# A change to a kernel

A Trainium2 kernel in Tile for eight cores. Each change is traced through the code before it is run; then its result is given, and at the end why.

## The inputs

From the reference program:

~~~python
kernel_name = 'mk_xattn_ffn_d1_seqx_r8_7d4d0a'
~~~

The reference program's inputs, by name, type and shape, before any split over the cores:

~~~text
x: bfloat16 [32, 128, 128]
ctx_1024: bfloat16 [32, 128, 128]
L0_xattn_W_qkv: bfloat16 [128, 3072]
L0_xattn_W_out: bfloat16 [1024, 128]
L0_xattn_b_out: bfloat16 [128]
L0_ffn_Wg: bfloat16 [16, 128]
L0_ffn_bg: bfloat16 [16]
L0_ffn_Wgu: bfloat16 [16, 128, 256]
L0_ffn_bgu: bfloat16 [16, 256]
L0_ffn_Wd: bfloat16 [16, 128, 128]
L0_ffn_bd: bfloat16 [16, 128]
~~~

## The kernel

This version passes the check below.

~~~python
import concourse.bass as bass
from concourse import mybir
from concourse.libnrt import CoreAddress, get_dma_mask_from_physical, logical_to_physical_core_id
F32 = mybir.dt.float32
BF = mybir.dt.bfloat16
FH = mybir.dt.float16
ACT = mybir.ActivationFunctionType
ALU = mybir.AluOpType
AX = mybir.AxisListType
ENG = mybir.EngineType
B8 = ("core_a", "core_b", "hbm")
NB, NH, NE, T = 4, 16, 16, 512
NSEL = 4
CLIP_V = (0, 6, 11)
TORD = (0, 1)
PAIRS = (4, 7, 9, 12)
DVE_H = (8, 10, 13, 15)
SAFE_LO, SAFE_HI = 1e-16, 1e16
GMAX = 11.914 / (1.0 + 2.718281828459045 ** -11.914)
def input_shard_spec():
    return {"x": (B8, None, None), "ctx_1024": (B8, None, None)}
def kernel(tc, ins, outs):
    nc = tc.nc
    x, ctx = ins["x"], ins["ctx_1024"]
    out = outs[0]
    V, S, P, G = nc.vector, nc.scalar, nc.tensor, nc.gpsimd
    with tc.sbuf_pool(name="const", bufs=1) as cp, tc.sbuf_pool(name="work", bufs=3) as wp, \
            tc.sbuf_pool(name="slow", bufs=1) as fp, \
            tc.tile_pool(name="ps", bufs=1, space=bass.MemoryType.PSUM) as pp, \
            tc.manual_schedule(engines={ENG.PE, ENG.Activation, ENG.DVE, ENG.Pool}):
        def bank(dt=F32):
            return pp.tile([128, 512 if dt == F32 else 1024], dt, tag="bk", name="bk", bufs=6)
        def half():
            return bank(FH)
        x2t = [pp.tile([128, 4, 128], F32, name=f"x2t{k}") for k in range(2)]
        x2p = [x2t[b % 2][:, b // 2] for b in range(NB)]
        xt = cp.tile([128, NB, 128], BF, name="xt")
        ct = cp.tile([128, NB, 128], BF, name="ct")
        xc = cp.tile([128, NB, 128], BF, name="xc")
        wqkv = cp.tile([128, 3072], BF, name="wqkv")
        wout = cp.tile([128, 8, 128], BF, name="wout")
        wgu = cp.tile([128, NE, 256], BF, name="wgu")
        wd = cp.tile([128, NE, 128], BF, name="wd")
        sm = cp.tile([16, 128 + 256], BF, name="sm")
        bd = cp.tile([128, 128], BF, name="bd")
        brow = cp.tile([128, 128 + 16], BF, name="brow")
        wb = fp.tile([128, 6144], BF, tag="wqf", name="wb")[:, 0:4096].rearrange("p (e f) -> p e f", e=NE)
        wgu2 = cp.tile([128, NE, 256], FH, name="wgu2")
        bgs = cp.tile([16, 256], FH, name="bgs")
        bgc = cp.tile([16, 1], BF, name="bgc")
        wg0 = cp.tile([16, 1], F32, name="wg0")
        wgd = cp.tile([16, 128], F32, name="wgd")
        whl = cp.tile([16, 2, 128], FH, name="whl")
        xn2 = cp.tile([128, NB, 128], FH, name="xn2")
        W = ins["L0_xattn_W_qkv"]
        S.preload_act_table_set("natural_log_exp_and_others")
        idh = cp.tile([128, 128], FH, name="idh")
        idb = cp.tile([128, 128], BF, name="idb")
        one0 = cp.tile([128, 128], BF, name="one0")
        epsr = cp.tile([128, 1], F32, name="epsr")
        v = cp.tile([128, NB, NH, 65], FH, name="v")
        sel = cp.tile([128, NSEL, 128], FH, name="sel")
        cwT = cp.tile([128, T], FH, name="cwT")
        wz = cp.tile([128, T], BF, name="wz")
        V.memset(wz[:], 0.0)
        V.memset(idh[:], 0.0)
        V.memset(epsr[:], 1e-5)
        V.memset(brow[:], 0.0)
        V.memset(bd[:], 0.0)
        V.memset(one0[:], 0.0)
        V.memset(one0[0:1], 1.0)
        onec = cp.tile([128, 1], BF, name="onec")
        nc.sync.dma_start(out=xc[:], in_=x[:, :, :].rearrange("b p d -> (b p) d").rearrange("(p j) d -> p j d", j=NB))
        S.dma_start(out=ct[:], in_=ctx[:, :, :].rearrange("b p d -> (b p) d").rearrange("(p j) d -> p j d", j=NB))
        nc.sync.dma_start(out=wqkv[:, 1024:2048], in_=W[:, 1024:2048])
        S.dma_start(out=wqkv[:, 2048:3072], in_=W[:, 2048:3072])
        nc.sync.dma_start(out=wqkv[:, 0:1024], in_=W[:, 0:1024])
        nc.sync.dma_start(out=xt[:], in_=x[:, :, :].rearrange("b p d -> p b d"))
        nc.sync.dma_start(out=wout[:], in_=ins["L0_xattn_W_out"][:, :].rearrange("(c p) d -> p c d", p=128))
        nc.sync.dma_start(out=sm[:, 0:128], in_=ins["L0_ffn_Wg"][:, :])
        nc.sync.dma_start(out=sm[:, 128:384], in_=ins["L0_ffn_bgu"][:, :])
        nc.sync.dma_start(out=brow[0:1, 0:128], in_=ins["L0_xattn_b_out"][:].unsqueeze(0))
        nc.sync.dma_start(out=brow[0:1, 128:144], in_=ins["L0_ffn_bg"][:].unsqueeze(0))
        nc.sync.dma_start(out=bd[0:16], in_=ins["L0_ffn_bd"][:, :])
        nc.sync.dma_start(out=bgc[:], in_=ins["L0_ffn_bg"][:].unsqueeze(1))
        nc.sync.dma_start(out=wgu[:], in_=ins["L0_ffn_Wgu"][:, :, :].rearrange("e h f -> h e f"))
        nc.sync.dma_start(out=wb, in_=ins["L0_ffn_Wgu"][:, 0, :].unsqueeze(0).to_broadcast([128, NE, 256]))
        nc.sync.dma_start(out=wd[:], in_=ins["L0_ffn_Wd"][:, :, :].rearrange("e f h -> f e h"))
        G.affine_select(out=idh[:], in_=idh[:], pattern=[[-1, 128]], compare_op=ALU.not_equal,
                        fill=1.0, base=0, channel_multiplier=1)
        V.tensor_copy(idb[:], idh[:])
        G.memset(onec[:], 1.0)
        G.memset(v[:, :, :, 64:65], 1.0)
        pw = bank()
        for i in range(5):
            P.matmul(pw[:], wz[:, 0:128], wz[:], start=True, stop=True)
        xl = [xc[:, b] for b in range(NB)]
        xl2 = x2p
        rsall = cp.tile([128, 2, NB], F32, name="rsall")
        mvall = cp.tile([128, 2, NB, 2], F32, name="mvall")
        def ln_stats(src, bs, k):
            st = wp.tile([128, NB, 6], F32, name="st")
            for b in bs:
                V.bn_stats(out=st[:, b], in_=src[b])
            for b in bs:
                V.bn_aggr(out=mvall[:, k, b], in_=st[:, b])
        def ln_rstd(bs, k):
            s = slice(bs[0], bs[-1] + 1)
            lv = wp.tile([128, NB], F32, name="lv")
            S.activation(lv[:, s], mvall[:, k, s, 1], ACT.Ln, bias=epsr[:])
            S.activation(rsall[:, k, s], lv[:, s], ACT.Exp, scale=-0.5)
        def ln_apply(dst, src, b, k, eng):
            eng.tensor_scalar(out=dst[:, b, k:128], in0=src[b][:, k:128], scalar1=mvall[:, k, b, 0:1], scalar2=rsall[:, k, b:b + 1],
                              op0=ALU.subtract, op1=ALU.mult)
        xn = cp.tile([128, NB, 128], FH, name="xn")
        cT = cp.tile([128, T], BF, name="cT")
        xnT = cp.tile([128, T], FH, name="xnT")
        kT = cp.tile([128, 8, T], FH, name="kT")
        qT = cp.tile([128, 8, T], FH, name="qT")
        def cp_to(eng, o, i):
            if eng == "A":
                S.copy(o, i)
            else:
                V.tensor_copy(o, i)
        def proj(kind, j, eng):
            for i in range(len(eng)):
                p = bank()
                if kind == "v":
                    P.matmul(p[:], cT[:, j * 128:(j + 1) * 128], wqkv[:, 2048 + i * 512:2048 + (i + 1) * 512], start=True, stop=True)
                    cp_to(eng[i], v[:, j, i * 8:i * 8 + 8, 0:64], p[:].rearrange("p (h d) -> p h d", d=64))
                    continue
                dst, base, rhs = (kT, 1024, cT) if kind == "k" else (qT, 0, xnT)
                P.matmul(p[:], wqkv[:, base + (j + i) * 128:base + (j + i + 1) * 128], rhs[:], start=True, stop=True)
                cp_to(eng[i], dst[:, j + i], p[:])
        ln_stats(xl, [0, 1], 0)
        ln_rstd([0, 1], 0)
        p = bank(BF)
        for b in range(NB):
            P.transpose(p[:, b * 128:(b + 1) * 128], ct[:, b], idb[:])
        S.copy(cT[:].rearrange("d (p j) -> d p j", j=NB), p[:, 0:T].rearrange("d (j p) -> d p j", j=NB))
        ln_stats(xl, [2, 3], 0)
        ln_rstd([2, 3], 0)
        for w in (512, 128, 128):
            P.matmul(pw[:, 0:w], wz[:, 0:128], wz[:, 0:w], start=True, stop=True)
        ln_apply(xn, xl, 0, 0, V)
        ln_apply(xn, xl, 1, 0, V)
        ln_apply(xn, xl, 2, 0, V)
        ln_apply(xn, xl, 3, 0, V)
        px = [bank(FH), bank(FH)]
        xv = xnT[:].rearrange("d (p j) -> d p j", j=NB)
        proj("k", 0, "A")
        for b in range(2):
            P.transpose(px[0][:, b * 128:(b + 1) * 128], xn[:, b], idh[:])
        V.tensor_copy(xv[:, :, 0:2], px[0][:, 0:256].rearrange("d (j p) -> d p j", j=2))
        proj("k", 1, "A")
        for b in range(2, 4):
            P.transpose(px[1][:, (b - 2) * 128:(b - 1) * 128], xn[:, b], idh[:])
        V.tensor_copy(xv[:, :, 2:4], px[1][:, 0:256].rearrange("d (j p) -> d p j", j=2))
        proj("k", 2, "AV")
        proj("q", 0, "VA")
        proj("v", 0, "AV")
        proj("q", 2, "VA")
        proj("k", 4, "AV")
        proj("q", 4, "VA")
        G.memset(cwT[:], 0.0)
        G.memset(sel[:], 0.0)
        G.affine_select(out=sel[:], in_=sel[:], pattern=[[-1, NSEL], [0, 128]], compare_op=ALU.not_equal,
                        fill=1.0, base=0, channel_multiplier=1)
        bdh = cp.tile([128, 128], FH, name="bdh")
        G.memset(xn2[:, :, 0:1], 1.0)
        G.tensor_copy(wg0[:], sm[:, 0:1])
        G.tensor_scalar(out=wgd[:], in0=sm[:, 0:128], scalar1=wg0[:], scalar2=None, op0=ALU.subtract)
        G.tensor_copy(wgd[:, 0:1], bgc[:])
        G.tensor_copy(whl[:, 0], wgd[:])
        G.tensor_tensor(out=whl[:, 1], in0=wgd[:], in1=whl[:, 0], op=ALU.subtract)
        G.tensor_copy(bgs[:, 0:256:2], sm[:, 128:384:2])
        G.tensor_scalar(out=bgs[:, 1:256:2], in0=sm[:, 129:384:2], scalar1=1.0, scalar2=None, op0=ALU.add)
        for e in range(0, NE, 2):
            G.tensor_tensor(out=wgu2[:, e:e + 2], in0=wgu[:, e:e + 2], in1=wb[:, e:e + 2], op=ALU.subtract)
        nc.sync.dma_start(out=wgu2[0:1], in_=bgs[:])
        rcall = cp.tile([128, NB, NH], F32, name="rcall")
        pd, et, ot, oTt, pot, ptt, pl = {}, {}, {}, {}, {}, {}, {}
        def hb(n):
            return n % 2, n // 2
        def rcv(n, a):
            hf, b = hb(n)
            return rcall[:, b, hf * 8 + a * 4:hf * 8 + a * 4 + 4]
        def dots(n):
            hf, b = hb(n)
            bs = slice(b * 128, (b + 1) * 128)
            pd[n] = [bank(), bank()]
            for i in range(8):
                r = slice((i % 2) * 64, (i % 2) * 64 + 64)
                j = hf * 4 + i // 2
                P.matmul(pd[n][i % 2][:, (i // 2) * 128:(i // 2 + 1) * 128], kT[r, j, bs], qT[r, j, bs], start=True, stop=True)
        def expo(n):
            et[n] = [wp.tile([128, 4, 128], BF, name=f"e{a}") for a in range(2)]
            for a in range(2):
                S.activation(et[n][a][:].rearrange("p h q -> p (h q)"), pd[n][a][:], ACT.Exp, scale=0.125)
        def av(n, a):
            hf, b = hb(n)
            pot[n, a] = bank()
            for i in range(4):
                P.matmul(pot[n, a][:, i * 65:i * 65 + 65], et[n][a][:, i], v[:, b, hf * 8 + 2 * i + a], start=True, stop=True)
        def pov(n, a):
            return pot[n, a][:, 0:260].rearrange("p (h d) -> p h d", d=65)
        def rec(n, a):
            V.reciprocal(rcv(n, a), pov(n, a)[:, :, 64])
        def norm(n, a):
            if a == 0:
                ot[n] = wp.tile([128, 4, 2, 64], FH, name="o")
            V.tensor_tensor(out=ot[n][:, :, a], in0=pov(n, a)[:, :, 0:64], in1=rcv(n, a).unsqueeze(2).to_broadcast([128, 4, 64]), op=ALU.mult)
        def tr(n):
            of = ot[n][:].rearrange("p h a d -> p (h a d)")
            ptt[n] = half()
            for j in range(4):
                P.transpose(ptt[n][:, j * 128:(j + 1) * 128], of[:, j * 128:(j + 1) * 128], idh[:])
        def oev(n, eng):
            oTt[n] = wp.tile([128, 4, 128], FH, name="oT")
            cp_to(eng, oTt[n][:].rearrange("p j q -> p (j q)"), ptt[n][:, 0:512])
        def outp(n):
            hf, b = hb(n)
            for j in range(4):
                P.matmul(x2p[b], oTt[n][:, j], wout[:, hf * 4 + j], start=False, stop=False, skip_group_check=True)
        xn2T = cp.tile([128, T], FH, name="xn2T")
        wgh = cp.tile([128, 2, 16], FH, name="wgh")
        m8 = cp.tile([128, NB, 8], F32, name="m8")
        mid = cp.tile([128, NB], F32, name="mid")
        lg = cp.tile([128, NB, 16], F32, name="lg")
        mk = cp.tile([128, NB, 16], F32, name="mk")
        cw = cp.tile([128, NB, 16], FH, name="cw")
        def prep():
            pb = bank(FH)
            for k in range(2):
                P.transpose(pb[:, k * 16:k * 16 + 16], whl[:, k], idh[0:16, 0:16])
            V.tensor_copy(wgh[:].rearrange("p k e -> p (k e)"), pb[:, 0:32])
        def x2init():
            G.tensor_scalar(out=bdh[:], in0=bd[:], scalar1=1.702, scalar2=None, op0=ALU.mult)
            for b in range(NB):
                P.matmul(x2p[b], idb[:], xt[:, b], start=(b < 2), stop=False, skip_group_check=True)
                P.matmul(x2p[b], one0[:], brow[:, 0:128], start=False, stop=False, skip_group_check=True)
            P.matmul(x2t[0][:, 2], wz[:, 0:128], wz[:, 0:128], start=False, stop=False, skip_group_check=True)
        def warm(k):
            for i in range(k):
                P.matmul(x2t[0][:, 2], wz[:, 0:128], wz[:, 0:128], start=False, stop=False, skip_group_check=True)
        def warmb(k):
            w = bank()
            for i in range(k):
                P.matmul(w[:, 0:128], wz[:, 0:128], wz[:, 0:128], start=True, stop=True)
        def xn2tr(b):
            ptt["x", b] = half()
            P.transpose(ptt["x", b][:, 0:128], xn2[:, b], idh[:])
        def xn2ev(b, eng="V"):
            cp_to(eng, xn2T[:, b * 128:(b + 1) * 128], ptt["x", b][:, 0:128])
        def logits(b):
            pl[b] = bank()
            P.matmul(pl[b][:, 0:16], xn2T[:, b * 128:(b + 1) * 128], wgh[:, 0], start=True, stop=False)
            P.matmul(pl[b][:, 0:16], xn2T[:, b * 128:(b + 1) * 128], wgh[:, 1], start=False, stop=True)
        ls = cp.tile([128, NB, 16], F32, name="ls")
        def top2(b, copy=True):
            V.max(out=m8[:, b], in_=pl[b][:, 0:16])
            if copy:
                V.tensor_copy(ls[:, b], pl[b][:, 0:16])
        def route(b):
            m = [m8[:, b, k:k + 1].to_broadcast([128, 16]) for k in range(2)]
            G.tensor_tensor(out=lg[:, b], in0=ls[:, b], in1=m[0], op=ALU.subtract)
            G.tensor_tensor(out=ls[:, b], in0=ls[:, b], in1=m[1], op=ALU.subtract)
            G.tensor_scalar(out=mk[:, b], in0=ls[:, b], scalar1=0.0, scalar2=None, op0=ALU.is_ge)
            G.tensor_tensor(out=lg[:, b], in0=lg[:, b], in1=ls[:, b], op=ALU.add)
        def route_v(b):
            L = pl[b][:, 0:16]
            V.tensor_tensor(out=mid[:, b:b + 1], in0=m8[:, b, 0:1], in1=m8[:, b, 1:2], op=ALU.add)
            V.tensor_scalar(out=mk[:, b], in0=L, scalar1=m8[:, b, 1:2], scalar2=None, op0=ALU.is_ge)
            V.tensor_scalar(out=lg[:, b], in0=L, scalar1=2.0, scalar2=mid[:, b:b + 1], op0=ALU.mult, op1=ALU.subtract)
        good = cp.tile([128, 68], BF, name="good")
        chk = cp.tile([128, 68], BF, name="chk")
        flg = cp.tile([1, 1], mybir.dt.int32, name="flg")
        def goodness(o, w, src):
            G.tensor_scalar(out=good[:, o:o + w], in0=src, scalar1=SAFE_LO, scalar2=None, op0=ALU.is_ge)
            G.tensor_scalar(out=chk[:, o:o + w], in0=src, scalar1=SAFE_HI, scalar2=None, op0=ALU.is_le)
        extra = {-2: [("k", 6, "AV"), ("q", 6, "VA"), ("v", 1, "AV")], -1: [("v", 2, "AV"), ("v", 3, "VA")]}
        for n in range(-2, 6):
            if n + 2 < 8:
                dots(n + 2)
                expo(n + 2)
            if n in (3, 5):
                ln_rstd([(n - 3) // 2], 1)
            for kind, j, eng in extra.get(n, []):
                proj(kind, j, eng)
            if n == -1:
                x2init()
            if 0 <= n + 1 < 8:
                for a in range(2):
                    av(n + 1, a)
                rec(n + 1, 0)
                rec(n + 1, 1)
            if 0 <= n:
                tr(n)
                oev(n, "V" if n in (3, 5) else "A")
            if 0 <= n + 1 < 8:
                norm(n + 1, 0)
                norm(n + 1, 1)
            if 0 <= n - 1:
                outp(n - 1)
            if n == 0:
                prep()
            if n == 4:
                xn2tr(0)
                xn2ev(0)
            if n == 5:
                logits(0)
            if n == 3:
                ln_apply(xn2, xl2, 0, 1, V)
            if n in (2, 4):
                ln_stats(xl2, [(n - 2) // 2], 1)
        av(7, 0)
        av(7, 1)
        outp(5)
        warmb(4)
        tr(6)
        oev(6, "A")
        rec(7, 0)
        rec(7, 1)
        norm(7, 0)
        norm(7, 1)
        tr(7)
        st = wp.tile([128, NB, 6], F32, name="st")
        V.bn_stats(out=st[:, 2], in_=x2p[2])
        outp(6)
        V.bn_aggr(out=mvall[:, 1, 2], in_=st[:, 2])
        ln_rstd([2], 1)
        oev(7, "V")
        goodness(0, 64, rcall[:].rearrange("p b h -> p (b h)"))
        warmb(4)
        outp(7)
        top2(0)
        ln_apply(xn2, xl2, 2, 1, V)
        route(0)
        V.bn_stats(out=st[:, 3], in_=x2p[3])
        xn2tr(2)
        xn2ev(2, "A")
        warmb(5)
        V.bn_aggr(out=mvall[:, 1, 3], in_=st[:, 3])
        ln_rstd([3], 1)
        ln_apply(xn2, xl2, 1, 1, V)
        logits(2)
        top2(2)
        xn2tr(1)
        warmb(4)
        xn2ev(1, "A")
        S.preload_act_table_set("silu_and_others")
        ln_apply(xn2, xl2, 3, 1, V)
        xn2tr(3)
        route(2)
        logits(1)
        warmb(4)
        xn2ev(3)
        top2(1, False)
        route_v(1)
        goodness(64, 4, rsall[:, 1])
        G.tensor_tensor(out=good[:], in0=chk[:], in1=good[:], op=ALU.mult)
        logits(3)
        pgs, ss, us, ht, pcs, scs, rs = {}, {}, {}, {}, {}, {}, {}
        def paired(i):
            return i in PAIRS or i - 1 in PAIRS
        def slot(d, i, dt, name, bufs):
            if i in d:
                return d[i]
            if not paired(i):
                d[i] = wp.tile([128, T], dt, name=name, bufs=bufs)[:]
            else:
                k = i if i in PAIRS else i - 1
                t = wp.tile([128, 2, T], dt, name=name + "2", bufs=min(bufs, 4))
                d[k], d[k + 1], d["p", k] = t[:, 0], t[:, 1], t[:].rearrange("p k t -> p (k t)")
            return d[i]
        def gu(i, then=None):
            pgs[i] = [bank()]
            if then is not None:
                pcs[then] = bank()[:]
            pgs[i].append(bank())
            for k in range(2):
                P.matmul(pgs[i][k][:], wgu2[:, i, k:256:2], xn2T[:], start=True, stop=True)
        def silu(i):
            S.activation(slot(ss, i, BF, "s", 4), pgs[i][0][:], ACT.Silu, scale=1.702)
        def relu(i):
            if i not in CLIP_V:
                S.copy(slot(rs, i, FH, "r", 3), pgs[i][1][:])
        def up_clip(i):
            V.tensor_scalar(out=slot(us, i, BF, "u", 6), in0=pgs[i][1][:], scalar1=8.0, scalar2=-6.0, op0=ALU.min, op1=ALU.max)
        def selmm(i):
            if i < NSEL:
                if i not in pcs:
                    pcs[i] = bank()[:]
                P.matmul(pcs[i], sel[:, i], cwT[:], start=True, stop=True)
        def cwspread():
            for e in range(NSEL, NE):
                if paired(e):
                    if e in PAIRS:
                        pcb = cp.tile([128, 2, T], FH, name=f"pcb{e}")
                        pcs["p", e] = pcb[:].rearrange("p k t -> p (k t)")
                    pcs[e] = pcb[:, int(e not in PAIRS)]
                else:
                    pcs[e] = cp.tile([128, T], FH, name=f"pcb{e}")[:]
                nc.sync.dma_start(out=pcs[e], in_=cwT[e:e + 1].unsqueeze(1).to_broadcast([1, 128, T]))
        late = []
        def flush():
            while late:
                m = late.pop()
                V.tensor_tensor(out=ht[m][:], in0=scs[m], in1=us[m], op=ALU.mult)
        def pre(i):
            slot(scs, i, BF, "sc", 6)
            V.tensor_scalar(out=ss[i], in0=ss[i], scalar1=GMAX, scalar2=None, op0=ALU.min)
            if i not in CLIP_V:
                V.tensor_scalar(out=slot(us, i, BF, "u", 6), in0=rs[i], scalar1=8.0, scalar2=-6.0, op0=ALU.min, op1=ALU.max)
            G.tensor_tensor(out=scs[i], in0=ss[i], in1=us[i], op=ALU.mult)
        def dve(i):
            if i in PAIRS:
                return
            if i in TORD:
                ht[i] = wp.tile([128, T], BF, name="h", bufs=8)
                V.tensor_tensor(out=ht[i][:], in0=scs[i], in1=pcs[i], op=ALU.mult)
                return
            k = ("p", i - 1) if paired(i) else i
            slot(us, i, BF, "u", 6)
            slot(scs, i, BF, "sc", 6)
            for m in ((i - 1, i) if paired(i) else (i,)):
                ht[m] = wp.tile([128, T], BF, name="h", bufs=8)
            if i < NSEL:
                V.scalar_tensor_tensor(out=scs[k], in0=ss[k], scalar=GMAX, in1=pcs[k], op0=ALU.min, op1=ALU.mult)
            else:
                V.tensor_scalar(out=ss[k], in0=ss[k], scalar1=GMAX, scalar2=None, op0=ALU.min)
            flush()
            if i == NE - 1:
                V.tensor_tensor(out=scs[k], in0=ss[k], in1=pcs[k], op=ALU.mult)
            if i not in CLIP_V:
                V.tensor_scalar(out=us[k], in0=rs[k], scalar1=8.0, scalar2=-6.0, op0=ALU.min, op1=ALU.max)
            elif i:
                if i > 1:
                    up_clip(i)
            if NSEL <= i < NE - 1:
                V.tensor_tensor(out=scs[k], in0=ss[k], in1=pcs[k], op=ALU.mult)
            for m in ((i - 1, i) if paired(i) else (i,)):
                if m in DVE_H:
                    late.append(m)
                else:
                    G.tensor_tensor(out=ht[m][:], in0=scs[m], in1=us[m], op=ALU.mult)
        def down(i):
            for b in range(NB):
                P.matmul(x2p[b], ht[i][:, b * 128:(b + 1) * 128], wd[:, i], start=False, stop=(i == NE - 1),
                         skip_group_check=True)
        def check():
            nonlocal pf
            pf = bank()
            P.matmul(pf[0:1, 0:68], onec[:], good[:], start=True, stop=True)
        pf = None
        def fallback():
            def f32(name, shape, src, eng):
                t = fp.tile(shape, F32, name=name)
                eng.tensor_copy(t[:], src)
                return t
            def bk():
                return pp.tile([128, 512], F32, tag="bk", name="bk", bufs=6)
            idf = f32("idf", [128, 128], idh[:], V)
            wqf = fp.tile([128, 3072], F32, tag="wqf", name="wqf")
            V.tensor_copy(wqf[:], wqkv[:])
            wof = f32("wof", [128, 8, 128], wout[:], V)
            pb = pp.tile([128, 1024], BF, tag="bk", name="bk", bufs=6)
            P.transpose(pb[:, 0:16], sm[:, 0:128], idb[0:16, 0:16])
            P.transpose(pb[:, 16:32], sm[:, 128:384:2], idb[0:16, 0:16])
            P.transpose(pb[:, 32:48], sm[:, 129:384:2], idb[0:16, 0:16])
            wgf = f32("wgf", [128, 16], pb[:, 0:16], V)
            bs17 = fp.tile([128, 16], F32, name="bs17")
            bu1 = fp.tile([128, 16], F32, name="bu1")
            V.tensor_scalar(out=bs17[:], in0=pb[:, 16:32], scalar1=1.702, scalar2=None, op0=ALU.mult)
            V.tensor_scalar(out=bu1[:], in0=pb[:, 32:48], scalar1=1.0, scalar2=None, op0=ALU.add)
            x2f = fp.tile([128, NB, 128], F32, name="x2f")
            xfT = fp.tile([128, T], F32, name="xfT")
            cfT = fp.tile([128, T], F32, name="cfT")
            for j in range(NB):
                for dst in (xfT, cfT):
                    f = fp.tile([128, 128], F32, name="f", bufs=2)
                    if dst is xfT:
                        V.tensor_scalar(out=f[:], in0=xc[:, j], scalar1=mvall[:, 0, j, 0:1], scalar2=rsall[:, 0, j:j + 1],
                                        op0=ALU.subtract, op1=ALU.mult)
                    else:
                        V.tensor_copy(f[:], ct[:, j])
                    p = bk()
                    P.transpose(p[:, 0:128], f[:], idf[:])
                    V.tensor_copy(dst[:].rearrange("d (p j) -> d j p", j=NB)[:, j], p[:, 0:128])
            for b in range(NB):
                two = [xfT[:, b * 128:(b + 1) * 128], cfT[:, b * 128:(b + 1) * 128]]
                qk = fp.tile([128, 2, 8, 128], F32, name="qk")
                for w in range(2):
                    for j in range(8):
                        p = bk()
                        P.matmul(p[:, 0:128], wqf[:, w * 1024 + j * 128:w * 1024 + j * 128 + 128], two[w], start=True, stop=True)
                        V.tensor_copy(qk[:, w, j], p[:, 0:128])
                vf = fp.tile([128, 1024], F32, name="vf")
                for i in range(2):
                    p = bk()
                    P.matmul(p[:], two[1], wqf[:, 2048 + i * 512:2560 + i * 512], start=True, stop=True)
                    V.tensor_copy(vf[:, i * 512:(i + 1) * 512], p[:])
                of = fp.tile([128, 1024], F32, name="of")
                mx = fp.tile([128, NH], F32, name="mx")
                su = fp.tile([128, NH], F32, name="su")
                for h in range(NH):
                    r = slice((h % 2) * 64, (h % 2) * 64 + 64)
                    p = bk()
                    P.matmul(p[:, 0:128], qk[r, 0, h // 2], qk[r, 1, h // 2], start=True, stop=True)
                    V.tensor_reduce(out=mx[:, h:h + 1], in_=p[:, 0:128], axis=AX.X, op=ALU.max)
                    V.tensor_scalar(out=mx[:, h:h + 1], in0=mx[:, h:h + 1], scalar1=-0.125, scalar2=None, op0=ALU.mult)
                    ef = fp.tile([128, 128], F32, name="f", bufs=2)
                    S.activation(ef[:], p[:, 0:128], ACT.Exp, scale=0.125, bias=mx[:, h:h + 1])
                    V.tensor_reduce(out=su[:, h:h + 1], in_=ef[:], axis=AX.X, op=ALU.add)
                    V.reciprocal(su[:, h:h + 1], su[:, h:h + 1])
                    p = bk()
                    P.transpose(p[:, 0:128], ef[:], idf[:])
                    eT = fp.tile([128, 128], F32, name="eT", bufs=2)
                    V.tensor_copy(eT[:], p[:, 0:128])
                    p = bk()
                    P.matmul(p[:, 0:64], eT[:], vf[:, h * 64:h * 64 + 64], start=True, stop=True)
                    V.tensor_scalar(out=of[:, h * 64:h * 64 + 64], in0=p[:, 0:64], scalar1=su[:, h:h + 1], scalar2=None, op0=ALU.mult)
                oT = fp.tile([128, 8, 128], F32, name="oTf")
                for j in range(8):
                    p = bk()
                    P.transpose(p[:, 0:128], of[:, j * 128:(j + 1) * 128], idf[:])
                    V.tensor_copy(oT[:, j], p[:, 0:128])
                p = bk()
                for j in range(8):
                    P.matmul(p[:, 0:128], oT[:, j], wof[:, j], start=(j == 0), stop=(j == 7))
                V.tensor_tensor(out=x2f[:, b], in0=p[:, 0:128], in1=xt[:, b], op=ALU.add)
                p = bk()
                P.matmul(p[:, 0:128], one0[:], brow[:, 0:128], start=True, stop=True)
                V.tensor_tensor(out=x2f[:, b], in0=p[:, 0:128], in1=x2f[:, b], op=ALU.add)
                st = fp.tile([128, 6], F32, name="stf")
                mv = fp.tile([128, 2], F32, name="mvf")
                V.bn_stats(out=st[:], in_=x2f[:, b])
                V.bn_aggr(out=mv[:], in_=st[:])
                S.activation(mv[:, 1:2], mv[:, 1:2], ACT.Ln, bias=epsr[:])
                S.activation(mv[:, 1:2], mv[:, 1:2], ACT.Exp, scale=-0.5)
                f = fp.tile([128, 128], F32, name="f", bufs=2)
                V.tensor_scalar(out=f[:], in0=x2f[:, b], scalar1=mv[:, 0:1], scalar2=mv[:, 1:2], op0=ALU.subtract, op1=ALU.mult)
                p = bk()
                P.transpose(p[:, 0:128], f[:], idf[:])
                fT = fp.tile([128, 128], F32, name="fT", bufs=2)
                V.tensor_copy(fT[:], p[:, 0:128])
                V.tensor_copy(xn2T[:, b * 128:(b + 1) * 128], p[:, 0:128])
                p = bk()
                P.matmul(p[:, 0:16], fT[:], wgf[:], start=True, stop=True)
                V.tensor_copy(lg[:, b], p[:, 0:16])
                p = bk()
                P.matmul(p[:, 0:16], one0[:], brow[:, 128:144], start=True, stop=True)
                V.tensor_tensor(out=lg[:, b], in0=p[:, 0:16], in1=lg[:, b], op=ALU.add)
                V.max(out=m8[:, b], in_=lg[:, b])
                V.tensor_scalar(out=mk[:, b], in0=lg[:, b], scalar1=m8[:, b, 1:2], scalar2=None, op0=ALU.is_ge)
                V.tensor_scalar(out=lg[:, b], in0=lg[:, b], scalar1=m8[:, b, 0:1], scalar2=None, op0=ALU.subtract)
                S.activation(lg[:, b], lg[:, b], ACT.Exp)
                V.tensor_tensor(out=mk[:, b], in0=mk[:, b], in1=lg[:, b], op=ALU.mult)
                V.tensor_reduce(out=mid[:, b:b + 1], in_=mk[:, b], axis=AX.X, op=ALU.add)
                V.reciprocal(mid[:, b:b + 1], mid[:, b:b + 1])
                V.tensor_scalar(out=cw[:, b], in0=mk[:, b], scalar1=mid[:, b:b + 1], scalar2=1.0 / 1.702, op0=ALU.mult, op1=ALU.mult)
                pt = pp.tile([128, 1024], FH, tag="bk", name="bk", bufs=6)
                P.transpose(pt[0:16, 0:128], cw[:, b], idh[:])
                V.tensor_copy(cwT[0:16, b * 128:(b + 1) * 128], pt[0:16, 0:128])
            for e in range(NE):
                p = bk()
                P.matmul(p[:], wgu[:, e, 0:256:2], xn2T[:], start=True, stop=True)
                sf = fp.tile([128, T], F32, name="sf")
                S.activation(sf[:], p[:], ACT.Silu, scale=1.702, bias=bs17[:, e:e + 1])
                V.tensor_scalar(out=sf[:], in0=sf[:], scalar1=GMAX, scalar2=None, op0=ALU.min)
                p = bk()
                P.matmul(p[:], wgu[:, e, 1:256:2], xn2T[:], start=True, stop=True)
                uf = fp.tile([128, T], F32, name="uf")
                V.tensor_scalar(out=uf[:], in0=p[:], scalar1=bu1[:, e:e + 1], scalar2=8.0, op0=ALU.add, op1=ALU.min)
                V.tensor_scalar(out=uf[:], in0=uf[:], scalar1=-6.0, scalar2=None, op0=ALU.max)
                V.tensor_tensor(out=uf[:], in0=uf[:], in1=sf[:], op=ALU.mult)
                p = bk()
                P.matmul(p[:], idh[:, e:e + 1].to_broadcast([128, 128]), cwT[:], start=True, stop=True)
                hf = fp.tile([128, T], BF, name="hf")
                V.tensor_tensor(out=hf[:], in0=p[:], in1=uf[:], op=ALU.mult)
                for b in range(NB):
                    P.matmul(x2p[b], hf[:, b * 128:(b + 1) * 128], wd[:, e], start=(e == 0 and b < 2), stop=False, skip_group_check=True)
            for b in range(NB):
                P.matmul(x2p[b], cwT[:, b * 128:(b + 1) * 128], bdh[:], start=False, stop=(b >= 2), skip_group_check=True)
                V.tensor_tensor(out=mine[:, b * 128:(b + 1) * 128], in0=x2p[b], in1=x2f[:, b], op=ALU.add)
        th = cp.tile([128, NB, 16], F32, name="th")
        def cwf(lo, hi):
            S.activation(th[:, lo:hi], lg[:, lo:hi], ACT.Tanh, scale=0.5)
            V.scalar_tensor_tensor(out=cw[:, lo:hi], in0=th[:, lo:hi], scalar=1.0, in1=mk[:, lo:hi], op0=ALU.add, op1=ALU.mult)
        def cwev(lo, hi):
            for b in range(lo, hi):
                P.transpose(pcw[0:16, b * 128:(b + 1) * 128], cw[:, b], idh[:])
            V.tensor_scalar(out=cwT[0:16, lo * 128:hi * 128], in0=pcw[0:16, lo * 128:hi * 128], scalar1=0.5 / 1.702, scalar2=None, op0=ALU.mult)
        gu(0)
        silu(0)
        gu(1)
        pcw = half()
        top2(3, False)
        route_v(3)
        cwf(0, 4)
        silu(1)
        relu(1)
        up_clip(0)
        gu(2)
        silu(2)
        relu(2)
        pre(0)
        cwev(0, 4)
        cwspread()
        selmm(2)
        gu(3)
        silu(3)
        relu(3)
        pre(1)
        selmm(0)
        dve(2)
        selmm(3)
        gu(4)
        silu(4)
        relu(4)
        dve(0)
        dve(3)
        selmm(1)
        gu(5)
        silu(5)
        relu(5)
        dve(1)
        gu(6)
        for b in range(NB):
            P.matmul(x2p[b], cwT[:, b * 128:(b + 1) * 128], bdh[:], start=False, stop=False, skip_group_check=True)
        check()
        for i in range(4, NE):
            dve(i)
            if i + 2 < NE:
                silu(i + 2)
                relu(i + 2)
            if i + 3 < NE:
                gu(i + 3)
            if i >= 13:
                warm(6)
            if i >= 4:
                down(i - 4)
            if i == 5:
                V.tensor_reduce(out=flg[:], in_=pf[0:1, 0:68], axis=AX.X, op=ALU.min)
        flush()
        down(NE - 4)
        down(NE - 3)
        flag = nc.values_load(flg[:], engines=(ENG.PE, ENG.Activation, ENG.DVE), min_val=0, max_val=128)
        down(NE - 2)
        down(NE - 1)
        mine = cp.tile([128, T], BF, name="mine")
        for k in range(2):
            cp_to("VA"[k], mine[:].rearrange("p (h k d) -> p k h d", k=2, d=128)[:, k], x2t[k][:, 0:2])
        with tc.If(flag != 128, preferred_fallthrough_block=False):
            fallback()
        GRP = ((1, 2, 3), (4, 5), (6, 7))
        every = [nc.dram_tensor(f"every{k}", [len(g), NB, 128, 128], BF) for k, g in enumerate(GRP)]
        for i in range(2):
            (nc.sync, S)[i].dma_start(out=out[2 * i:2 * i + 2].rearrange("b p d -> p b d"),
                                      in_=mine[:].rearrange("p (b d) -> p b d", b=NB)[:, 2 * i:2 * i + 2])
        with tc.collective(replica_groups=[list(range(8))], shared_outs=[e[:] for e in every], sems=3) as cc:
            for arm in tc.SwitchCoreId([ENG.Pool, ENG.SP, ENG.Activation], n=256):
                rank = arm.logical % 8
                to = [logical_to_physical_core_id(arm.logical - rank + r, arm.node_id_4) for r in range(8)]
                masks = [get_dma_mask_from_physical(q, to[0]) for q in to]
                if rank:
                    dst = CoreAddress.from_physical(to[0])
                    k = [rank in g for g in GRP].index(True)
                    cc.remote_dma(every[k][rank - GRP[k][0]].rearrange("b p d -> p b d"), mine[:].rearrange("p (b d) -> p b d", b=NB),
                                  remote_sem=cc.sems[k], pid=dst.pnc, routing_id=dst.rid, dma_engine_mask=masks[rank])
                else:
                    cc.wait_entry_barrier(synchronizes=[e[:] for e in every])
                    for k, g in enumerate(GRP):
                        cc.wait_inc(cc.sems[k], sum(bin(masks[r]).count("1") for r in g), acquire=[every[k][:]])
                        (nc.sync, S, nc.sync)[k].dma_start(
                            out=out[4 * g[0]:4 * g[-1] + 4].rearrange("b p d -> (b p d)").rearrange("(k n) -> k n", n=2048),
                            in_=every[k][:].rearrange("r b p d -> (r b p d)").rearrange("(k n) -> k n", n=2048))
~~~

## The check

Each version is built for the chip and then run in the instruction-level simulator with its race detector on. The run must end, and the outputs must be finite and agree with the reference within bounds. A version can fail by a data race, a semaphore race, a deadlock, NaN or inf, wrong values, a read of memory that it has not written, or a refusal by the build. The simulator fills memory that was never written with NaN and refuses most reads of bytes that still belong to an earlier tile. Tile gives a tile its slot at its first write; tiles of one tag take their slots in the order in which the code first writes them, while other ready work may be reordered; a deadlock over slots is found when the kernel is built.

## Change 1, to the kernel above

~~~diff
--- before.py
+++ after.py
@@ -11,10 +11,10 @@
 B8 = ("core_a", "core_b", "hbm")
 NB, NH, NE, T = 4, 16, 16, 512
 NSEL = 4
-CLIP_V = (0, 6, 11)
+CLIP_V = (0, 6)
 TORD = (0, 1)
 PAIRS = (4, 7, 9, 12)
-DVE_H = (8, 10, 13, 15)
+DVE_H = (8, 10, 13, 14, 15)
 SAFE_LO, SAFE_HI = 1e-16, 1e16
 GMAX = 11.914 / (1.0 + 2.718281828459045 ** -11.914)
 def input_shard_spec():
~~~

### Trace

1. Hunk, line 1: `CLIP_V` loses 11. This touches `relu(11)`, `dve(11)`, tag "r" (bufs 3), and the PSUM bank `pgs[11][1]` of tag "bk". Line 2: `DVE_H` gains 14. This touches `dve(14)`, the list `late`, `flush()` in `dve(15)`, and tiles `ht[14]`, `scs[14]`, `us[14]`. No shape, index range, semaphore or bufs count is edited.

2. Who writes `rs[11]`? `PAIRS = (4, 7, 9, 12)` covers 4,5,7,8,9,10,12,13, so 11 is unpaired. At loop trip i=9, `relu(i + 2)` now runs `S.copy(slot(rs, 11, FH, "r", 3), pgs[11][1][:])`. `gu(11)` was issued at trip i=8, so the bank is written first. At trip i=11, `if i not in CLIP_V` reads `rs[k]` with k=11, the key just filled. The reader finds its writer under the same name.

3. Is the branch exclusive? `elif i:` with `up_clip(i)` no longer runs for 11, so `us[11]` is written once, by the tensor_scalar. `slot(us, 11, ...)` was already called earlier in `dve(11)`, and the tensor_scalar writes that same AP.

4. Does tag "r" stall? Unpaired first writes run 1, 2, 3, 11, 14, 15 (0 and 6 are still in `CLIP_V`, pairs use "r2"). With three slots, 11 takes the slot of 1, whose last reader is in `pre(1)`; 14 takes that of 2, read in `dve(2)`; 15 takes that of 3, read in `dve(3)`. All three reads are issued on the vector queue before trip i=4, while the copies come at trips 9, 12 and 13. No wait points forward. The tag already had three slots filled by 1, 2, 3, so no bytes are added.

5. PSUM rotation: could the bank of `pgs[11][1]` be held longer? Its last reader was `up_clip(11)` at trip 11; it is now the ACT copy at trip 9, ahead of `gu(12)`. Six "bk" slots serve two banks per expert, and later `gu` calls wait on an earlier release than before. The added ACT copy sits between `silu(11)` and `silu(12)`, and its PSUM input depends only on `gu(11)`'s matmul. PE and ACT touch this bank through a dependency that Tile tracks, so there is no collision.

6. Values for expert 11: the up projection passes through fp16 and is then clipped to [-6, 8] and stored as bf16. fp16 carries more mantissa than the bf16 result, and experts 1, 2, 3, 14, 15 take the same path. The change is a rounding far below the bf16 step already present. A [128, 512] fp16 SBUF source with two immediates is legal on VectorE, and ScalarE reading fp32 PSUM into SBUF is legal.

7. Does `ht[14]` get written before `down(14)`? The list by hand: `dve(13)` issues 12 on Pool and appends 13. `dve(14)` runs `flush()`, writing `ht[13]`, then appends 14. `dve(15)` runs its min on `ss[15]`, then `flush()` pops 14 and writes `ht[14]`, then appends 15. The `flush()` after the loop writes `ht[15]`. Trip 15 calls only `down(11)`; `down(NE - 2)` comes after the loop. The write precedes the read.

8. Could `scs[14]` or `us[14]` be overwritten before that delayed read? Unpaired "u" and "sc" first writes run 0, 1, 2, 3, 6, 11, 14, 15 with six slots, so 15 takes the slot of an earlier tile that is already released. Moreover, `scs[15]` and `us[15]` are written after `flush()` in `dve(15)`. The inputs of `ht[14]` are intact.

9. Tag "h", bufs 8: first writes run 2, 0, 3, 1, 4, 5, ... 12, 13, 14, 15. Moving 14 to DVE leaves it after 13 and before 15. It takes the slot of 6, last read by `down(6)` at trip 10; 15 takes that of 7, read at trip 11. Neither PE read depends on `ht[14]`, so no cycle forms.

10. Engine crossing: the Pool instruction for 14 disappears, and its product now follows `scs[14]` and `us[14]`, both written on DVE. The Trainium skill warns that on VectorE the DRAIN does not make a same-engine read-after-write safe without a semaphore; Tile tracks these tile accesses and places the needed semaphores, so the pair is ordered. The operands are SBUF bf16 tiles spanning all partitions, so both start in one quadrant.

11. Remaining places: `fallback()` uses neither tuple, and `mine` is written after all `down` calls. The riskiest new access is the delayed `ht[14]` product, closed by `flush()` inside `dve(15)` ahead of `down(NE - 2)`. No fault was found; the forecast is that the version passes.

Verdict before the run: it passes the check (chance of passing: 95 in 100).

### Result

The version passed the check.

## Why change 1 passed

A near version read memory that it had not written, or went out of bounds:

~~~text
concourse.bass_interp.WorkerFailure: Worker process crashed during simulation: 1 (exit code 1), 2 (exit code 1), 3 (exit code 1), 4 (exit code 1), 5 (exit code 1), 6 (exit code 1), 7 (exit code 1), 8 (exit code 1)
Worker 1 raised RuntimeError: Attempt to read data for sbuf tensor u2_940 (id: 139) accessed memory that's uninitialized
(The other workers' errors are in this exception's `raised`, and on stderr.)
~~~

From that version to this one:

~~~diff
--- before.py
+++ after.py
@@ -12,8 +12,8 @@
 NB, NH, NE, T = 4, 16, 16, 512
 NSEL = 4
-CLIP_V = (0, 8)
+CLIP_V = (0, 6)
 TORD = (0, 1)
 PAIRS = (4, 7, 9, 12)
-DVE_H = (8, 10, 13, 15)
+DVE_H = (8, 10, 13, 14, 15)
 SAFE_LO, SAFE_HI = 1e-16, 1e16
 GMAX = 11.914 / (1.0 + 2.718281828459045 ** -11.914)
~~~

What makes this edit safe is that every index whose ReLU copy is skipped still gets its clipped tile written in full.

- Taking 11 out of `CLIP_V` makes `relu(11)` fill `rs[11]` at trip 9. `dve(11)` then reads it under the same key, since 11 is unpaired.
- The indices that remain, 0 and 6, are unpaired too. `up_clip(0)` and, in `dve(6)`, `up_clip(i)` therefore write whole [128, T] tiles.

The near version had `CLIP_V = (0, 8)`, and 8 is the second half of pair (7, 8). `dve(7)` returns at `if i in PAIRS`. `dve(8)` takes the `elif`, and `up_clip(8)` writes only `us[8]`, `t[:, 1]` of the "u2" tile. The joint write through `us[k]` is skipped, so `us[7]` has no writer. `G.tensor_tensor(out=ht[m][:], in0=scs[m], in1=us[m], op=ALU.mult)` with m = 7 then likely raised the message, which names `u2_940` but no instruction. The rule comes from the code: a clipped index must lie outside every pair.

The move of 14 to `DVE_H` holds because `flush()` in `dve(15)` writes `ht[14]` before `down(NE - 2)` reads it. On a chip: not run.

The trace in hindsight. Steps 2 and 7 decided it: the writer of `rs[11]` under its own unpaired key, and the order of `flush()` before `down(NE - 2)`. The recount agrees: copies at trips 9, 12 and 13; "h" first writes 2, 0, 3, 1, then 4 to 15 in eight slots, so 14 follows 6 and 15 follows 7. Step 11 named the delayed `ht[14]` product as the riskiest access; the near version's fault lay in the other edited line, which steps 2 and 3 had closed for 11. The pass settles that the build found no deadlock over the slots of steps 4, 8 and 9, and it settles the rounding of step 6 within the check's bounds.

To carry over. When a list that selects a per-index path is edited in code that also fuses indices into pairs, check for each listed index that it is unpaired, or that both halves of its tile have a writer before the first read.
